# A change to a kernel

A Trainium2 kernel in raw Bass. Each change is traced through the code before it is run; then its result is given, and at the end why.

## The inputs

From the reference program:

~~~python
kernel_name = 'mk_early_fusion_d2_tok_img512_r4_6f2d3e'
~~~

The reference program's inputs, by name, type and shape:

~~~text
x: float32 [32, 1, 128, 128]
txt: float32 [32, 77, 128]
L0_tok_W1_w: float32 [128, 256]
L0_tok_W1_b: float32 [128]
L0_tok_W1_sw: float32 [128, 256]
L0_tok_W1_sb: float32 [128]
L0_tok_W2_w: float32 [128, 256]
L0_tok_W2_b: float32 [128]
L0_tok_W2_sw: float32 [128, 256]
L0_tok_W2_sb: float32 [128]
L0_tok_W3_w: float32 [128, 128]
L0_tok_W3_b: float32 [128]
L0_tok_eps_in1: float32 [256]
L0_tok_eps_out1: float32 [128]
L0_tok_eps_in2: float32 [256]
L0_tok_eps_out2: float32 [128]
L0_attn_w_qkv: float32 [384, 128]
L0_attn_w_proj: float32 [128, 128]
L0_attn_b_proj: float32 [128]
L0_ffn_gfc1_w: float32 [128, 128]
L0_ffn_gfc1_b: float32 [128]
L0_ffn_gfc2_w: float32 [8, 128]
L0_ffn_gfc2_b: float32 [8]
L0_ffn_W1: float32 [512, 128]
L0_ffn_b1: float32 [512]
L0_ffn_W2: float32 [128, 512]
L0_ffn_b2: float32 [128]
L0_ffn_ln_g: float32 [128]
L0_ffn_ln_b: float32 [128]
L0_ffn_tv_W1: float32 [8, 512, 128]
L0_ffn_tv_b1: float32 [8, 512]
L0_ffn_tv_W2: float32 [8, 128, 512]
L0_ffn_tv_b2: float32 [8, 128]
L0_ffn_tv_ln_g: float32 [8, 128]
L0_ffn_tv_ln_b: float32 [8, 128]
L1_attn_Wq: float32 [128, 128]
L1_attn_bq: float32 [128]
L1_attn_Wk: float32 [128, 128]
L1_attn_bk: float32 [128]
L1_attn_Wv: float32 [128, 128]
L1_attn_bv: float32 [128]
L1_attn_Wp: float32 [128, 128]
L1_attn_bp: float32 [128]
L1_ffn_gate_w: float32 [8, 128]
L1_ffn_biases: float32 [8]
L1_ffn_w1: float32 [8, 128, 256]
L1_ffn_w3: float32 [8, 128, 256]
L1_ffn_w2: float32 [8, 256, 128]
L1_ffn_sw1: float32 [128, 256]
L1_ffn_sw3: float32 [128, 256]
L1_ffn_sw2: float32 [256, 128]
~~~

## The kernel

This version passes the check below. Parts that the changes do not touch are left out, as marked.

~~~python
from contextlib import ExitStack
import concourse.bass as bass
from concourse import mybir
P = 128
B, NP_, NT, D = 32, 64, 77, 128
# ... lines 6 to 11 stand in the diff
NSUB = CH // SUB
H, HD = 8, 16
HT = H * NTAIL
E = 8
HID = 256
M = 384
MS = M // P
SPLIT = [0, 9, 18, 26, 32]
# ... lines 20 to 36 left out
F = 512
# ... lines 38 to 44 left out
AX = mybir.AxisListType.X
F32 = mybir.dt.float32
F32R = mybir.dt.float32r
CONST = {}
_at = 0
for _name, _n in (("ident", 128), ("centre", 128), ("average", 128), ("pos", NP_), ("jmask", 8),
                  ("hmask", H), ("even", 1), ("odd", 1), ("pair", 64), ("vmask", 128), ("tmask", HT), ("dsel", NTAIL), ("rep", 72),
# ... lines 52 to 56 left out
VECS = ["W1_b", "W1_sb", "W2_b", "W2_sb", "eps_out1", "eps_out2", "W3_b", "b_proj", "gfc1_b",
        "ln_g", "ln_b", "bq", "bk", "bv", "bp", "b1n", "b2n", "eo1", "eo2", "lng", "lnb", "bpn",
        "eps", "tmp0", "tmp1", "bqe", "bqo"]
VEC = {n: i for i, n in enumerate(VECS)}
SLOT = {n: i for i, n in enumerate(["W3", "gfc1", "proj", "v0", "Wq", "Wk", "Wv", "Wp",
# ... lines 62 to 69 stand in the diff
         "aux_set", "table", "ranks", "counts", "r_mm", "r_x", "r_tmm", "r_tx", "ranks_in", "bn", "mv_ready", "ln_rows", "rs_ready"]
NORMS = ["ln1", "ln2", "lnf", "lna"]
def is_known(u):
    return isinstance(u, int)
def reuse(eng, sem, u, depth):
    if is_known(u):
        if u >= depth:
            eng.wait_ge(sem, u - depth + 1)
    else:
        eng.wait_ge(sem, u - depth + 1)
def reuse3(eng, sem, u):
    if not is_known(u) or u >= 2:
        eng.wait_ge(sem, u * 3 - 3)
def at_least(eng, sem, value):
    if not is_known(value) or value > 0:
        eng.wait_ge(sem, value)
def run_steps(eng, units, lag, body, head):
    total = units + lag
    rounds = (units - head) // 2
    for t in range(head):
        body(t, t % 2)
    with eng.Fori(0, rounds) as i:
        for r in range(2):
            body(i * 2 + (head + r), r)
    for t in range(head + 2 * rounds, total):
        body(t, t % 2)
def moe_steps(eng, body):
    last = NSH + RT - 1
    def at(g):
# ... lines 99 to 112 left out
def runs(c):
    found = []
    for i in range(MS * c, MS * c + MS):
# ... lines 116 to 118 left out
        elif found and found[-1][2] is not None:
            at, n, u, _ = found[-1]
# ... lines 121 to 131 left out
def live(t, k, units):
    return not is_known(t) or 0 <= t - k < units
def early_fusion(nc, x, txt, tok, attn0, ffn, attn1, moe, const, out):
    xs = nc.dram_tensor("rows_by_expert", (WHERE * M, RW), F32, kind="Internal").ap()
    yt = nc.dram_tensor("rows_by_token", (1 + 2 * HOMES + 2 * M, D), F32, kind="Internal").ap()
    with ExitStack() as ctx:
# ... lines 138 to 145 left out
        def S(name):
            if name not in sems:
                sems[name] = ctx.enter_context(nc.semaphore(name))
            return sems[name]
        ps = [ctx.enter_context(nc.psum_tensor(f"ps{i}", [P, 512], F32)) for i in range(2)]
        ps3a = ctx.enter_context(nc.psum_tensor("ps3a", [P, 3, 512], F32))
        ps3b = ctx.enter_context(nc.psum_tensor("ps3b", [P, 3, 512], F32))
        bank = [ps[0][:, :], ps[1][:, :]] + [ps3a[:, i, :] for i in range(3)] + [ps3b[:, i, :] for i in range(3)]
        hT = sb("hT", [P, T])
        xn = sb("xn", [P, T])
# ... lines 156 to 158 left out
        pq = sb("pq", [P, 2, P])
        early = ctx.enter_context(ExitStack())
        arena = sb("arena", [P, B * FW + B * F], scope=early)
        def C(name, rows=P):
            a, n = CONST[name]
            return cst[0:rows, a:a + n]
        def V(name, rows=P):
            return vec[0:rows, VEC[name]:VEC[name] + 1]
        def W(name):
            return wT[:, SLOT[name], :]
        used = [0]
        def take(n):
            a = used[0]
            used[0] += n
            assert used[0] <= arena.shape[1], used[0]
            return arena[:, a:a + n]
        ident = C("ident")
        xp = take(2 * 2048).rearrange("p (t r w c) -> p t r w c", t=2, r=16, w=8)
        xq = take(2 * 2048).rearrange("p (t w n) -> p t w n", t=2, w=8)
        xT = take(2 * 2048).rearrange("p (k n) -> p k n", k=2)
        wN = take(len(SLOT) * P).rearrange("p (s c) -> p s c", s=len(SLOT))
        wqk = take(2 * P).rearrange("p (s c) -> p s c", s=2)
        txn = take(B * D).rearrange("p (b d) -> p b d", b=B)
        sw = take(2 * 256).rearrange("p (k n) -> p k n", k=2)
        wraw = take(2 * 256).rearrange("p (k n) -> p k n", k=2)
        ei = take(2 * 256).rearrange("p (k n) -> p k n", k=2)
        ea = take(2 * 256).rearrange("p (k n) -> p k n", k=2)
        mish = take(2 * 5 * 512).rearrange("p (a k n) -> p a k n", a=2, k=5)
# ... lines 187 to 198 stand in the diff
        tvc = sb("tvc", [P, 2, 1024], scope=early)
        tvb = sb("tvb", [E + 1, F + D], scope=early)
        g9 = sb("g9", [E + 1, B + 1], scope=early)
        gblk = sb("gblk", [P, 8, B], scope=early)
        gcol = sb("gcol", [72, B], scope=early)
# ... lines 204 to 212 left out
        ln_early = wst[:, :, :].rearrange("p k n -> p (k n)")[:, 0:4 * CH].rearrange("p (k n) -> p k n", k=4)
# ... lines 214 to 217 left out
        ln_late = sb("ln_late", [P, 4, CH])
# ... lines 219 to 284 left out
        GB_, UB_, YB, XB, RB = (0, 2), (1, 3), 4, 5, 6
        def expert(part, kind, e, k):
            at = (HI13, LO13)[part] + kind * HID + k * P if kind < 2 else (HI2, LO2)[part] + k * P
            return wparts[:, e, at:at + P]
        def kind_part(part, kind):
            at = (HI13, LO13)[part] + kind * HID if kind < 2 else (HI2, LO2)[part]
            return wparts[:, :, at:at + HID]
        def raw_kind(kind):
            return wraw_e[:, kind * (E + 1) * HID:(kind + 1) * (E + 1) * HID].rearrange("p (e h) -> p e h", e=E + 1)
        def chunk(buf, c, n=CH):
            return buf[:, bass.ds(c * n, n)]
        def sample(buf, b):
            return buf[:, bass.ds(b * N, N)]
# ... lines 298 to 303 stand in the diff
            if w == 0:
                return w1m[:, :, 0:F].rearrange("p b (j g) -> p g j b", j=8)[:, bass.ds(c * 8 + 2 * s, 2)]
            v = w2m[:, :, :].rearrange("p b (k j g) -> p g k j b", k=4, j=8)
            return v[:, bass.ds(c * 2 + s // 2, 1), 2 * (s % 2):2 * (s % 2) + 2].rearrange("p a k j b -> p (a k) j b")
# ... lines 308 to 312 left out
        for t in range(2):
            for k in range(2):
                for half in range(2):
                    turns.append((f"x{t}", [(xq[:, t, 4 * half + i, k * P:(k + 1) * P], P) for i in range(4)],
                                  xT[:, k, t * 1024:(t + 1) * 1024].rearrange("p (q w) -> p w q", w=8)[:, 4 * half:4 * half + 4, :], P))
            for g in ((2, 0), (1, 3))[t]:
                rows = P if g < 3 else E
                turns.append(("noisy" if g == 2 else "natural", [(wN[0:rows, 4 * g + i, :], rows) for i in range(4)],
                              wT[:, 4 * g:4 * g + 4, 0:rows], rows))
        for g in range(8):
            turns.append(("text", [(txn[0:NT, 4 * g + i, :], NT) for i in range(4)],
                          hT[:, 4 * g * N:(4 * g + 4) * N].rearrange("p (b n) -> p b n", n=N)[:, :, NP_:N], NT))
# ... lines 325 to 327 left out
        def _(sp):
            first = CONST["tri"][0]
            sp.dma_start(cst[:, 0:first], const[:, 0:first]).then_inc(S("const_in"), 16)
            for k, n in enumerate(("1", "2")):
                sp.dma_start(ei[:, k, :], tok[f"eps_in{n}"].unsqueeze(0).to_broadcast([P, 256])).then_inc(S("noise_in"), 16)
                sp.dma_start(V(f"eps_out{n}"), tok[f"eps_out{n}"].unsqueeze(1)).then_inc(S("noise_in"), 16)
# ... lines 334 to 337 left out
            for k, n in enumerate(("1", "2")):
                sp.dma_start(sw[:, k, :], tok[f"W{n}_sw"]).then_inc(S("noisew_in"), 16)
                sp.dma_start(wraw[:, k, :], tok[f"W{n}_w"]).then_inc(S("noisew_in"), 16)
                sp.dma_start(V(f"W{n}_sb"), tok[f"W{n}_sb"].unsqueeze(1)).then_inc(S("noisew_in"), 16)
                sp.dma_start(V(f"W{n}_b"), tok[f"W{n}_b"].unsqueeze(1)).then_inc(S("noisew_in"), 16)
# ... lines 343 to 349 left out
            sp.dma_start(V("W3_b"), tok["W3_b"].unsqueeze(1)).then_inc(S("w3b_in"), 16)
# ... lines 351 to 353 left out
            for n, a in {"b_proj": attn0["b_proj"], "gfc1_b": ffn["gfc1_b"], "ln_g": ffn["ln_g"],
                         "ln_b": ffn["ln_b"], "bq": attn1["bq"], "bk": attn1["bk"], "bv": attn1["bv"], "bp": attn1["bp"]}.items():
                sp.dma_start(V(n), a.unsqueeze(1)).then_inc(S("vec_in"), 16)
# ... lines 357 to 365 left out
            for w, (tv, base) in enumerate((("tv_W1", "W1"), ("tv_W2", "W2"))):
                tvr = ffn[tv].rearrange("e (j g) c -> (e j) (g c)", j=8)
                bsr = ffn[base].rearrange("(j g) c -> j (g c)", j=8)
                def load(n, r):
                    for half in range(2):
                        if not (is_known(n) and n == 0):
                            sp.wait_ge(S("mg_low"), n * 8 + (4 * r + 2 * half - 6))
                        at, cols = (n * 2 + (r - 8 * w)) * 1024 + 512 * half, slice(512 * half, 512 * half + 512)
# ... lines 374 to 395 left out
            rows = xs.rearrange("(t p s) c -> t p s c", p=P, s=MS)
# ... lines 397 to 442 left out
            for c, (i0, n, u0, g) in enumerate(PARTS):
                if g is not None:
                    sp.wait_ge(S("o_done"), c + 1)
                    for v in range(SPLIT[g], SPLIT[g + 1]):
                        a = NTAIL * (v - SPLIT[g])
                        sp.dma_start(out[v, P:N], ysum[a:a + NTAIL, 1, i0 + n - 1]).then_inc(S("tails_stored"), 16)
            sp.wait_ge(S("tails_stored"), 16 * B)
        def by_sample(buf):
            return buf[:, :].rearrange("p (u n) -> p u n", n=N)
        def kept(u, n=1):
            return by_sample(hT)[:, u:u + n, 0:P]
        def row1(u):
            return by_sample(xn)[:, u, 0:RW]
        def ln_pe(pe, name):
            done = NCH * NORMS.index(name)
            ln_a = ln_early if name in ("ln1", "ln2") else ln_late
            src = xn if name == "lnf" else hT
            follows = name == "lna"
            def body(t, r):
                if live(t, 0, NCH):
# ... lines 463 to 477 stand in the diff
                    if t >= 3 or follows:
                        pe.wait_ge(S("ln_var_read"), t + (done - 2))
                    pe.matmul(bank[4 + q % 2][:, 0:CH], C("average"), ln_a[:, q, :], start=True, stop=True).then_inc(S("ln_var"), 1)
            for t in range(NCH + 1):
                body(t, t % 4)
        def ln_act(act, name):
            done = NCH * NORMS.index(name)
            ln_a = ln_early if name in ("ln1", "ln2") else ln_late
            follows = name == "lna"
            for t in range(NCH + 2):
                if live(t, 0, NCH):
# ... lines 489 to 495 stand in the diff
                    act.activation(ln_a[:, q, :], ln_a[:, q, :], ACT.Exp, scale=-0.5).then_inc(S("ln_rs"), 1)
                if live(t, 1, NCH):
                    q = (t - 1) % 4
                    act.wait_ge(S("ln_var"), t + done)
                    act.activation(ln_a[:, q, :], bank[4 + q % 2][:, 0:CH], ACT.Ln, bias=V("eps")).then_inc(S("ln_var_read"), 1)
        def ln_dve(dve, name):
            done = NCH * NORMS.index(name)
            ln_a = ln_early if name in ("ln1", "ln2") else ln_late
# ... lines 504 to 506 left out
            def body(t, r):
                if name == "lnf" and t in (5, 8):
                    high_part(t // 8)
                if name == "lna" and t == 0:
# ... lines 511 to 519 stand in the diff
                body(t, t % 4)
        @block.gpsimd
        def _(pool):
            pool.memset(V("eps"), LN_EPS).then_inc(S("eps_set"), 1)
            pool.memset(g9[:, B:B + 1], 1.0).then_inc(S("g9_ones"), 1)
            for c in range(4):
                pool.wait_ge(S("tok_n"), c + 1)
                pool.tensor_tensor(mish[:, c % 2, 4, :], mish[:, c % 2, 0, :], mish[:, c % 2, 2, :], ALU.mult).then_inc(S("tok_p"), 1)
            meet(pool, "ln1")
# ... lines 529 to 543 stand in the diff
                        pool.wait_ge(S("mg_high"), n * 8 + (4 * r + s + 1))
                        pool.tensor_tensor(mg_low[:, s, :], tvc[:, r, s * 256:(s + 1) * 256],
                                           mg_high[:, s, :].bitcast(F32), ALU.subtract).then_inc(S("mg_low"), 1)
            pool.wait_ge(S("mg_act"), 32)
            pool.wait_ge(S("mg_dve"), 32)
            def stage_w(t, r):
                reuse(pool, S("f_y"), t, 2)
                pool.tensor_copy(wst[:, r, F:2 * F], w2m[:, bass.ds(t, 1), :].rearrange("p a f -> p (a f)")).then_inc(S("f_w2"), 1)
            run_steps(pool, B, 0, stage_w, 2)
# ... lines 553 to 565 left out
            pool.tensor_copy(xr2[:, :, D + 1], C("row2")).then_inc(S("rows_set"), 1)
            for g in range(NG):
                i = SPLIT[g + 1] + g
                pool.tensor_copy(x1_t[:, g, D + 1:RW], C("row1")[:, i:i + 1]).then_inc(S("rows_set"), 1)
# ... lines 570 to 574 left out
            pool.wait_ge(S("lnf_added"), NCH)
            pool.tensor_copy(htail[:, :].rearrange("p (u n) -> p u n", n=NTAIL), by_sample(hT)[:, :, P:N]).then_inc(S("htail_set"), 1)
            normed(pool, "lna", NCH)
            def repeat_tail(u):
                reuse(pool, S("b_tl_done"), u, 2)
                pool.tensor_copy(b_xt[:, u % 2, :].rearrange("p (h n) -> p h n", h=H),
                                 xn[:, u * N + P:(u + 1) * N].unsqueeze(1).to_broadcast([P, H, NTAIL])).then_inc(S("b_xt_set"), 1)
            def masked_tail(u):
                pool.wait_ge(S("b_qk_ready"), u + 1)
                reuse(pool, S("b_st_done"), u, 2)
                pool.tensor_tensor(b_qm[:, u % 2, :].rearrange("p (a e n) -> p a e n", a=4, e=2),
                                   b_q[:, u % 2, :, P:N].unsqueeze(1).to_broadcast([P, 4, 2, NTAIL]),
                                   C("hmask").rearrange("p (a e) -> p a e", a=4).unsqueeze(3).to_broadcast([P, 4, 2, NTAIL]), ALU.mult).then_inc(S("b_qm_ready"), 1)
            def tail_keys(u):
# ... lines 589 to 592 left out
                pool.tensor_tensor(b_tt[0:HT, r, :].rearrange("p (h n) -> p h n", h=H), b_e[0:HT, r, 8, P:N].unsqueeze(1).to_broadcast([HT, H, NTAIL]),
                                   C("tmask", HT).rearrange("p (h n) -> p h n", h=H), ALU.mult).then_inc(S("b_tk_ready"), 1)
            def keep_tail(u):
                pool.wait_ge(S("b_o_ready"), u + 1)
                pool.tensor_copy(otail[:, u * NTAIL:(u + 1) * NTAIL], b_o[:, u % 2, P:N]).then_inc(S("otail_set"), 1)
            def normed_rows(i, src, dst, rows):
                pool.tensor_scalar(dst[:, 0:D], src, m_mv[0:rows, i, 0:1], m_rs[0:rows, i:i + 1], ALU.subtract, ALU.mult).then_inc(S("x1_set"), 1)
# ... lines 600 to 606 left out
            def make_rows(g, i):
                dst, src, rows = rows_of(g, i)
# ... lines 609 to 614 left out
            def scatter(g, i):
                src, _, rows = rows_of(g, i)
# ... lines 617 to 659 left out
        def _(pe):
            pe.wait_ge(S("const_in"), 16)
            pe.wait_ge(S("psum_zero"), 8)
            def turn(units):
                for u in units:
                    kind, srcs, _, rows = turns[u]
# ... lines 666 to 677 left out
                    for i, (src, rows) in enumerate(srcs):
                        mm = pe.transpose(bank[5 + u % 3][:, i * rows:(i + 1) * rows], src, ident[0:rows, 0:rows])
                    mm.then_inc(S("turned"), 1)
            def product(c, j):
                for k in range(2):
                    mm = pe.matmul(bank[2 * (c % 2) + j], W(("n1", "n2")[j] + "ab"[k]), xT[:, k, 512 * c:512 * c + 512], start=k == 0, stop=k == 1)
# ... lines 684 to 692 left out
            def project(c):
# ... lines 694 to 696 left out
                pe.matmul(bank[4], W("W3"), tokx[:, c % 2, :], start=True, stop=True).then_inc(S("tok_y"), 1)
# ... lines 698 to 717 left out
            pe.matmul(bank[5][:, 0:P], wqk[:, 0, :], wqk[:, 1, :], start=True, stop=True)
            pe.matmul(bank[5][:, P:2 * P], wN[:, SLOT["v0"], :], W("proj"), start=True, stop=True)
            pe.wait_ge(S("wp_scaled"), 1)
            pe.matmul(bank[5][:, 2 * P:2 * P + 1], W("Wp"), V("bv"), start=True, stop=True).then_inc(S("wprod"), 1)
# ... lines 722 to 762 stand in the diff
                    normed(pe, "ln2", 9 + t)
                reuse(pe, S("gh_done"), t, 4)
                pe.matmul(bank[t % 4][:, 0:GB], W("gfc1"), chunk(xn, t, GB), start=True, stop=True).then_inc(S("gh_mm"), 1)
            pe.wait_ge(S("gh_sum"), B // 2)
            pe.matmul(bank[4][0:E, 0:B], W("gfc2")[:, 0:E], ghm[:, :], start=True, stop=True).then_inc(S("g_mm"), 1)
            pe.wait_ge(S("g9_ready"), 2)
            pe.matmul(bank[5][0:72, 0:B], C("rep", E + 1), g9[:, 0:B], start=True, stop=True).then_inc(S("grep_mm"), 1)
            pe.wait_ge(S("tvb_in"), 64)
            for k in range(5):
                mm = pe.matmul(bank[6][:, k * B:(k + 1) * B], tvb[:, k * P:(k + 1) * P], g9[:, 0:B], start=True, stop=True, skip_group_check=True)
            mm.then_inc(S("bm_mm"), 1)
            pe.wait_ge(S("gblk_ready"), 1)
            def merge(n, r):
                for s in range(4):
                    pe.wait_ge(S("mg_low"), n * 8 + (4 * r + s + 1))
                    if not (is_known(n) and n == 0):
                        pe.wait_ge(S("mg_act" if s % 2 == 0 else "mg_dve"), n * 4 + (2 * r + s // 2 - 3))
                    for k in range(2):
                        dst, at = bank[4 * r + s][:, k * 256:(k + 1) * 256], slice(k * P, (k + 1) * P)
                        pe.matmul(dst, mg_high[:, s, at], gb_high[:, :], start=True, stop=False, skip_group_check=True)
                        pe.matmul(dst, mg_high[:, s, at], gb_low[:, :], start=False, stop=False, skip_group_check=True)
                        mm = pe.matmul(dst, mg_low[:, s, at], gb_high[:, :], start=False, stop=True, skip_group_check=True)
                    mm.then_inc(S("mg_mm"), 1)
# ... lines 786 to 793 left out
            def ffn_step(t, r):
                if live(t, 0, B):
# ... lines 796 to 798 left out
                    for k in range(4):
                        mm = pe.matmul(bank[2 * r + k // 2][:, (k % 2) * N:(k % 2) * N + N], wst[:, r, k * P:(k + 1) * P],
                                       sample(xn, t), start=True, stop=True, skip_group_check=True)
                    mm.then_inc(S("f_mm"), 1)
                if live(t, 1, B):
# ... lines 804 to 808 left out
                    for k in range(4):
                        mm = pe.matmul(bank[4 + q][:, 0:N], wst[:, q, F + k * P:F + (k + 1) * P], hbuf[:, q, k, :],
                                       start=k == 0, stop=k == 3)
                    mm.then_inc(S("f_y"), 1)
# ... lines 813 to 818 left out
            def kept_tails(g):
# ... lines 820 to 823 left out
                m, at = tail_rows(g), slice(NTAIL * SPLIT[g], NTAIL * SPLIT[g + 1])
# ... lines 825 to 830 left out
            def attn1_step(t):
# ... lines 832 to 849 left out
                if live(t, 4, B):
# ... lines 851 to 853 left out
                    for at, left in ((0, b_v[:, r]), (N, None)):
                        for e in range(2):
                            for i in range(4):
                                rows = slice(32 * i, 32 * i + 32)
# ... lines 858 to 861 left out
                if live(t, 0, B) or live(t, 3, B):
                    at_least(pe, S("b_et_dve"), min(t - 2, B))
                    if live(t, 0, B):
# ... lines 865 to 872 left out
                        mm = pe.matmul(bank[0][:, N:2 * N], W("Wk"), xs_, start=True, stop=True, skip_group_check=True)
                    if live(t, 3, B):
                        u = t - 3
                        mm = pe.matmul(bank[0][:, 2 * N:2 * N + P], xn[:, u * N:u * N + P], W("Wv"), start=True, stop=True, skip_group_check=True)
                    mm.then_inc(S("b_qkv_done"), 1)
                if live(t, 1, B):
                    pe.wait_ge(S("b_qk_ready"), t)
                    for h in (0, 2, 1, 3, 4, 6, 5, 7):
# ... lines 881 to 883 left out
                        rows = slice(32 * i, 32 * i + 32)
                        mm = pe.matmul(bank[2 + i][:, e * N:e * N + N], b_q[rows, q, e, 0:P], b_k[rows, q, :], start=True, stop=True, skip_group_check=True)
                        if h == 7:
                            pe.wait_ge(S("b_qm_ready"), t)
                            mm = pe.matmul(bank[5][0:HT, 2 * N:3 * N], b_qm[:, q, :], b_k[:, q, :], start=True, stop=True, skip_group_check=True)
# ... lines 889 to 891 left out
                if live(t, 2, B):
# ... lines 893 to 896 left out
                    for h in range(H):
                        mm = pe.transpose(bank[6 + h // 4][:, (h % 4) * P:(h % 4) * P + P], b_e[:, r, h, 0:P], ident)
# ... lines 899 to 952 left out
            def turn_in(g, q):
                at_least(pe, S("x_lo"), g)
                if is_known(g) and g < NSH:
                    pe.wait_ge(S("x1_set"), MS * g + MS)
                    for at, n, u, k in runs(g):
                        for s in range(n):
                            src = x1_t[:, k, 0:D] if u is None else row1(u + s)[:, 0:D]
                            mm = pe.transpose(bank[XB][:, (at + s) * P:(at + s + 1) * P], src, ident)
                else:
                    at_least(pe, S(f"xrow_in{q}"), 8 * (g - NSH - q) + 16)
                    for s in range(MS):
                        mm = pe.transpose(bank[XB][:, s * P:(s + 1) * P], xrow[:, q, s, 0:D], ident)
                mm.then_inc(S("x_tp"), 1)
            def turn_out(g, q):
                at_least(pe, S("y_taken"), g + 1)
                at_least(pe, S("yrow"), g)
                for s in range(MS):
                    mm = pe.transpose(bank[RB][:, s * P:(s + 1) * P], yT[:, q, s * P:(s + 1) * P], ident)
# ... lines 971 to 991 left out
        def _(act):
            act.wait_ge(S("noise_in"), 64)
            act.activation(ea[:, :, :], ei[:, :, :], ACT.Abs).then_inc(S("f_abs"), 1)
            act.activation(V("tmp0"), V("eps_out1"), ACT.Abs).then_inc(S("f_abs"), 1)
            act.activation(V("tmp1"), V("eps_out2"), ACT.Abs).then_inc(S("f_abs"), 1)
            act.activation(ei[:, :, :], ei[:, :, :], ACT.Sign).then_inc(S("f_sign"), 1)
            act.activation(V("eps_out1"), V("eps_out1"), ACT.Sign).then_inc(S("f_sign"), 1)
            act.activation(V("eps_out2"), V("eps_out2"), ACT.Sign).then_inc(S("f_sign"), 1)
# ... lines 1000 to 1002 left out
            act.activation(V("eo1"), V("tmp0"), ACT.Sqrt).then_inc(S("f_sqrt"), 1)
            act.activation(V("eo2"), V("tmp1"), ACT.Sqrt).then_inc(S("f_sqrt"), 1)
            act.preload_act_table_set("natural_log_exp_and_others")
            def turned(units):
                for u in units:
                    kind, srcs, dst, rows = turns[u]
                    act.wait_ge(S("turned"), u + 1)
                    act.copy(dst, bank[5 + u % 3][:, 0:len(srcs) * rows].rearrange("p (a b) -> p a b", a=len(srcs))).then_inc(S("turned_out"), 1)
            def gate_bias(c):
# ... lines 1012 to 1014 left out
                act.activation(mish[:, c % 2, 0, :], bank[2 * (c % 2)], ACT.Identity, bias=V("b1n")).then_inc(S("tok_gb"), 1)
            def gate_exp(c):
                act.wait_ge(S("tok_m"), c + 1)
                act.activation(mish[:, c % 2, 1, :], mish[:, c % 2, 1, :], ACT.Exp).then_inc(S("tok_e"), 1)
# ... lines 1019 to 1030 left out
            turned(TEXT[4:8])
            gate_exp(3)
            act.wait_ge(S("wprod"), 1)
            act.activation(pq[:, 0, :], bank[5][:, 0:P], ACT.Copy, scale=D ** -0.5)
            act.copy(pq[:, 1, :], bank[5][:, P:2 * P])
# ... lines 1036 to 1059 stand in the diff
                reuse(act, S("gh_sum"), t, 4)
                act.activation(gate_hidden(t).rearrange("p a n -> p (a n)"), bank[t % 4][:, 0:GB], ACT.Relu, bias=V("gfc1_b")).then_inc(S("gh_done"), 1)
            for w in range(2):
                with act.Fori(4 * w, 4 * w + 4) as n:
                    for r in range(2):
                        for s in (0, 2):
                            act.wait_ge(S("mg_mm"), n * 8 + (4 * r + s + 1))
                            act.copy(merged_dst(w, n * 2 + (r - 8 * w), s),
# ... lines 1068 to 1071 left out
            def ffn_step(t, r):
                if live(t, 0, B):
                    reuse(act, S("f_mm"), t, 2)
                    act.copy(wst[:, r, 0:F], w1m[:, bass.ds(t, 1), 0:F].rearrange("p a f -> p (a f)")).then_inc(S("f_w1"), 1)
                if live(t, 1, B):
                    q = (r - 1) % 2
                    act.wait_ge(S("f_mm"), t)
                    reuse(act, S("f_y"), t - 1, 2)
                    act.activation(hbuf[:, q, 0, :], bank[2 * q][:, 0:N], ACT.Relu, bias=merged_bias(t - 1, 0))
                    act.activation(hbuf[:, q, 1, :], bank[2 * q][:, N:2 * N], ACT.Relu, bias=merged_bias(t - 1, 1)).then_inc(S("f_h_act"), 1)
# ... lines 1082 to 1086 left out
            def attn1_step(t):
                r, q = t % 2, (t - 1) % 2
                if live(t, 0, B) or live(t, 3, B):
                    act.wait_ge(S("b_qkv_done"), t + 1)
                    if live(t, 0, B):
# ... lines 1092 to 1094 left out
                        act.activation(b_k[:, r, :], bank[0][:, N:2 * N], ACT.Identity, bias=V("bk")).then_inc(S("b_qk_ready"), 1)
# ... lines 1096 to 1141 left out
            def split_x(g, q):
                src, n = bank[XB][:, 0:M], M
# ... lines 1144 to 1175 left out
        def _(dve):
# ... lines 1177 to 1185 left out
            dve.tensor_tensor(V("eo1"), V("eo1"), V("eps_out1"), ALU.mult).then_inc(S("n_f"), 1)
            dve.tensor_tensor(V("eo2"), V("eo2"), V("eps_out2"), ALU.mult).then_inc(S("n_f"), 1)
            dve.wait_ge(S("n_f"), 3)
            for k in range(2):
                dve.scalar_tensor_tensor(ea[:, k, :], ei[:, k, :], V(f"eo{k + 1}"), sw[:, k, :], ALU.mult, ALU.mult).then_inc(S("n_sw"), 1)
                dve.tensor_scalar(V(f"b{k + 1}n"), V(f"W{k + 1}_sb"), V(f"eo{k + 1}"), V(f"W{k + 1}_b"), ALU.mult, ALU.add).then_inc(S("n_b"), 1)
# ... lines 1192 to 1200 left out
            def to_stream(c):
                dve.wait_ge(S("tok_y"), c + 1)
                dve.scalar_tensor_tensor(hT[:, 8 * c * N:(8 * c + 8) * N].rearrange("p (b n) -> p b n", n=N)[:, :, 0:NP_],
                                         bank[4].rearrange("p (b n) -> p b n", n=NP_), V("W3_b"),
                                         C("pos").unsqueeze(1).to_broadcast([P, 8, NP_]), ALU.add, ALU.add).then_inc(S("tok_h"), 1)
            dve.wait_ge(S("w3b_in"), 16)
            clamp(0)
            for c in range(4):
# ... lines 1209 to 1214 left out
                dve.reciprocal(m[:, 3, :], m[:, 3, :]).then_inc(S("tok_r"), 1)
# ... lines 1216 to 1224 left out
                dve.scalar_tensor_tensor(tokx[:, c % 2, :], bank[2 * (c % 2) + 1], V("b2n"), m[:, 4, :], ALU.add, ALU.mult).then_inc(S("tok_x"), 1)
                if c == 1:
                    dve.wait_ge(S("turned_out"), len(X0) + len(X1))
                    dve.tensor_scalar(W("Wp"), W("Wp"), D ** -0.5, None, ALU.mult).then_inc(S("wp_scaled"), 1)
            dve.wait_ge(S("vec_in"), 16 * 10)
            for k, (v, n) in enumerate((("ln_g", "lng"), ("ln_b", "lnb"))):
                dve.tensor_scalar(tvln[:, k, :], W("tvg" if k == 0 else "tvs")[:, 0:E], V(v), None, ALU.subtract).then_inc(S("ln_d"), 1)
                dve.wait_ge(S("ln_d"), 3 * k + 1)
                dve.tensor_reduce(V(n), tvln[:, k, :], AX, ALU.add).then_inc(S("ln_d"), 1)
                dve.wait_ge(S("ln_d"), 3 * k + 2)
                dve.tensor_scalar(V(n), V(n), LN_MERGE, V(v), ALU.mult, ALU.add).then_inc(S("ln_d"), 1)
# ... lines 1236 to 1262 stand in the diff
                dve.tensor_reduce(ghm[:, 2 * t:2 * t + 2], gate_hidden(t), AX, ALU.add).then_inc(S("gh_sum"), 1)
            dve.wait_ge(S("g9_in"), 16)
            dve.wait_ge(S("g_mm"), 1)
            dve.memset(g9[:, 0:B], 1.0).then_inc(S("g9_ready"), 1)
# ... lines 1267 to 1271 left out
            dve.tensor_tensor(gblk[0:72, :, :], gcol[:, :].unsqueeze(1).to_broadcast([72, 8, B]),
                              C("jmask", 72).unsqueeze(2).to_broadcast([72, 8, B]), ALU.mult).then_inc(S("gblk_set"), 1)
# ... lines 1274 to 1286 left out
            def take(w, n, r, s):
                dve.wait_ge(S("mg_mm"), n * 8 + (4 * r + s + 1))
                dve.tensor_copy(merged_dst(w, n * 2 + (r - 8 * w), s),
                                bank[4 * r + s].rearrange("p (g j b) -> p g j b", g=2, j=8)).then_inc(S("mg_dve"), 1)
# ... lines 1291 to 1306 left out
            def ffn_step(t, r):
# ... lines 1308 to 1313 left out
                if live(t, 1, B):
                    q = (r - 1) % 2
                    dve.wait_ge(S("f_y"), t)
                    dve.scalar_tensor_tensor(sample(xn, t - 1), bank[4 + q][:, 0:N], merged_bias(t - 1, 4), sample(xn, t - 1), ALU.add, ALU.add).then_inc(S("f_res"), 1)
# ... lines 1318 to 1347 left out
            def choose(g):
# ... lines 1349 to 1409 left out
                for n in range(4):
                    src, dst = m_c[n % 2], m_c[1 - n % 2]
# ... lines 1412 to 1555 left out
                done(dve.tensor_tensor(m_b[:, :, :], tiles.unsqueeze(1).to_broadcast([P, E, E]), C("before").rearrange("p (a b) -> p a b", a=E), ALU.mult))
# ... lines 1557 to 1671 left out
def shape_constants(np):
    c = np.zeros((P, NCONST), np.float32)
    def put(name, a):
        at, n = CONST[name]
# ... lines 1676 to 1731 left out
~~~

## The check

Each version is built for the chip and then run in the instruction-level simulator with its race detector on. The run must end, and the outputs must be finite and agree with the reference within bounds. A version can fail by a data race, a semaphore race, a deadlock, NaN or inf, wrong values, a read of memory that it has not written, or a refusal by the build. The simulator fills memory that was never written with NaN and refuses most reads of bytes that still belong to an earlier tile.

## Change 1, to the kernel above

~~~diff
--- before.py
+++ after.py
@@ -6,6 +6,9 @@
 N = NP_ + NT
 T = B * N
 NTAIL = N - P
+Q = 4
+NQ = B // Q
+NW = P + 32
 CH = 376
 NCH = T // CH
 SUB = 94
@@ -62,8 +65,8 @@
                                     "n1a", "n1b", "n2a", "n2b", "gfc2", "gate", "tvg", "tvs"])}
 MEETINGS = ["ln1", "lnf"]
 ONCE = ["tok_n", "tok_p", "tok_g", "tok_v", "tok_h", "tok_y", "tok_gb", "tok_e", "tok_x", "tok_m", "tok_d", "tok_r", "tok_q",
-        "a_x_ready", "a_v_done", "a_u_done", "a_s_done", "a_t_done", "a_o_done", "a_u_ready", "a_v_ready", "a_e_ready",
-        "a_a_ready", "a_m_ready", "a_t_ready", "a_pads", "a_r", "a_h",
+        "a_x_ready", "a_v_done", "a_u_done", "a_s_done", "a_t_done", "a_tt_done", "a_o_done", "a_u_ready", "a_v_ready", "a_e_ready",
+        "a_a_ready", "a_m_ready", "a_t_ready", "a_tt_ready", "a_pads", "a_r", "a_h",
         "gh_done", "gh_mm", "gh_sum", "mg_high", "mg_low", "mg_act", "mg_dve", "mg_mm", "turned", "turned_out", "noisy"]
 AGAIN = ["ug", "uu", "silu", "prod", "h_hi", "h_lo", "dn", "y_taken", "x_hi", "x_lo", "x_tp", "y_tp", "yrow", "homes", "homei_set",
          "scattered", "y_out0", "y_out1", "w13_in0", "w13_in1", "w2_in0", "w2_in1", "xrow_in0", "xrow_in1", "o_done", "y_pair", "y_odd",
@@ -187,12 +190,15 @@
         tokx = take(2 * 512).rearrange("p (k n) -> p k n", k=2)
         tvln = sb("tvln", [P, 2, E], scope=early)
         used[0] = 0
-        a_u = take(2 * 2 * P).rearrange("p (k n) -> p k n", k=2)
-        a_x = take(2 * 2 * P).rearrange("p (k n) -> p k n", k=2)
-        a_v = take(2 * 2 * P).rearrange("p (k m n) -> p k m n", k=2, m=2)
-        a_e = take(2 * 2 * 2 * P).rearrange("p (k m n) -> p k m n", k=2, m=2)
-        a_t = take(2 * 2 * N).rearrange("p (k m n) -> p k m n", k=2, m=2)
-        a_m = take(2 * 6).rearrange("p (k m) -> p k m", k=2)
+        a_u = take(2 * Q * NW).rearrange("p (k j n) -> p k j n", k=2, j=Q)
+        a_xt = take(2 * P).rearrange("p (k j n) -> p k j n", k=2, j=Q)
+        a_v = take(2 * Q * P).rearrange("p (k j n) -> p k j n", k=2, j=Q)
+        a_e = take(2 * (Q + 1) * NW).rearrange("p (k j n) -> p k j n", k=2, j=Q + 1)
+        a_tt = take(2 * P).rearrange("p (k j n) -> p k j n", k=2, j=Q)
+        a_tk = take(2 * P).rearrange("p (k j n) -> p k j n", k=2, j=Q)
+        a_t = take(2 * Q * N).rearrange("p (k j n) -> p k j n", k=2, j=Q)
+        a_tv = take(2 * 3 * P).rearrange("p (k m n) -> p k m n", k=2, m=3)
+        a_m = take(2 * 3 * (Q + 1)).rearrange("p (k m) -> p k m", k=2)
         used[0] = 0
         w1m = take(B * FW).rearrange("p (b f) -> p b f", b=B)
         w2m = take(B * F).rearrange("p (b f) -> p b f", b=B)
@@ -298,6 +304,8 @@
         def meet(eng, phase):
             eng.drain().then_inc(S("engines_met"), 1)
             eng.wait_ge(S("engines_met"), 5 * (MEETINGS.index(phase) + 1))
+        def centred(name, t):
+            return bank[(6, 7, 0, 1)[t % 4] if name == "ln1" else t % 4][:, 0:CH]
         def normed(eng, name, chunks):
             eng.wait_ge(S("ln_out"), NCH * NORMS.index(name) + chunks)
         def merged_dst(w, c, s):
@@ -463,15 +471,13 @@
                     if t >= 4 or follows:
                         pe.wait_ge(S("ln_out"), t + (done - 3))
                     if name == "ln2" and t == 0:
-                        pe.wait_ge(S("a_u_ready"), B)
-                        pe.wait_ge(S("a_h"), -(-CH // N))
+                        pe.wait_ge(S("a_e_ready"), (Q + 1) * NQ)
+                        pe.wait_ge(S("a_h"), 2)
                     if name == "ln2" and t == 1:
-                        pe.wait_ge(S("a_e_ready"), B)
-                        pe.wait_ge(S("a_t_ready"), B)
-                        pe.wait_ge(S("a_h"), B)
+                        pe.wait_ge(S("a_h"), 2 * NQ)
                     if follows:
                         pe.wait_ge(S("lnf_added"), t + 1)
-                    pe.matmul(bank[r][:, 0:CH], C("centre"), chunk(src, t), start=True, stop=True).then_inc(S("ln_cen"), 1)
+                    pe.matmul(centred(name, t), C("centre"), chunk(src, t), start=True, stop=True).then_inc(S("ln_cen"), 1)
                 if live(t, 1, NCH):
                     q = (r - 1) % 4
                     pe.wait_ge(S("ln_sq"), t + done)
@@ -489,7 +495,7 @@
                     act.wait_ge(S("ln_cen"), t + (done + 1))
                     if t >= 4 or follows:
                         act.wait_ge(S("ln_out"), t + (done - 3))
-                    act.activation(ln_a[:, t % 4, :], bank[t % 4][:, 0:CH], ACT.Square).then_inc(S("ln_sq"), 1)
+                    act.activation(ln_a[:, t % 4, :], centred(name, t), ACT.Square).then_inc(S("ln_sq"), 1)
                 if live(t, 2, NCH):
                     q = (t - 2) % 4
                     act.wait_ge(S("ln_var_read"), t + (done - 1))
@@ -511,9 +517,9 @@
                     high_part(2)
                 dve.wait_ge(S("ln_rs"), t + (done + 1))
                 if name != "lnf":
-                    dve.tensor_tensor(chunk(xn, t), bank[r][:, 0:CH], ln_a[:, r, :], ALU.mult).then_inc(S("ln_out"), 1)
+                    dve.tensor_tensor(chunk(xn, t), centred(name, t), ln_a[:, r, :], ALU.mult).then_inc(S("ln_out"), 1)
                 else:
-                    dve.scalar_tensor_tensor(chunk(xn, t), bank[r][:, 0:CH], V("lng"), ln_a[:, r, :], ALU.mult, ALU.mult).then_inc(S("ln_out"), 1)
+                    dve.scalar_tensor_tensor(chunk(xn, t), centred(name, t), V("lng"), ln_a[:, r, :], ALU.mult, ALU.mult).then_inc(S("ln_out"), 1)
                     dve.wait_ge(S("ln_out"), t + (done + 1))
                     dve.scalar_tensor_tensor(chunk(hT, t), chunk(xn, t), V("lnb"), chunk(hT, t), ALU.add, ALU.add).then_inc(S("lnf_added"), 1)
             for t in range(NCH):
@@ -529,15 +535,15 @@
             pool.memset(tvc[64:P, :, :], 0.0).then_inc(S("tvc_zero"), 1)
             pool.memset(gblk[64:P, :, :], 0.0).then_inc(S("tvc_zero"), 1)
             pool.wait_ge(S("tvc_zero"), 2)
-            pool.memset(a_u[:, :, N:], 0.0).then_inc(S("a_pads"), 1)
-            pool.memset(a_x[:, :, N:], 0.0).then_inc(S("a_pads"), 1)
-            pool.memset(a_e[:, :, :, :], 0.0).then_inc(S("a_pads"), 1)
-            pool.memset(a_m[:, :, :], 1.0).then_inc(S("a_pads"), 1)
+            pool.memset(a_u[:, :, :, N:], 0.0).then_inc(S("a_pads"), 1)
+            pool.memset(a_e[:, :, :, N:], 0.0).then_inc(S("a_pads"), 1)
+            pool.memset(a_xt[:, :, :, :], 0.0).then_inc(S("a_pads"), 1)
+            pool.wait_ge(S("a_pads"), 3)
             normed(pool, "ln1", NCH)
-            def stage0(t, r):
-                reuse(pool, S("a_v_done"), t, 2)
-                pool.tensor_copy(a_x[:, r, 0:N], sample(xn, t)).then_inc(S("a_x_ready"), 1)
-            run_steps(pool, B, 0, stage0, 2)
+            for u in range(NQ):
+                if u >= 2:
+                    pool.wait_ge(S("a_tt_done"), u - 1)
+                pool.tensor_copy(a_xt[:, u % 2, :, 0:NTAIL], by_sample(xn)[:, Q * u:Q * u + Q, P:N]).then_inc(S("a_x_ready"), 1)
             with pool.Fori(0, 8) as n:
                 for r in range(2):
                     for s in range(4):
@@ -722,41 +728,84 @@
             project(3)
             meet(pe, "ln1")
             ln_pe(pe, "ln1")
-            normed(pe, "ln1", 9)
-            pe.wait_ge(S("a_pads"), 4)
-            def attn0_step(t, r):
-                q = (r - 1) % 2
-                if live(t, 0, B):
-                    reuse(pe, S("a_u_ready"), t, 1)
-                    pe.matmul(bank[0][:, 0:N], pq[:, 0, :], sample(xn, t), start=True, stop=True).then_inc(S("a_u_done"), 1)
-                if live(t, 3, B):
-                    pe.wait_ge(S("a_a_ready"), t - 2)
-                    reuse(pe, S("a_t_ready"), t - 3, 2)
-                    for i, (m, at) in enumerate(((0, 0), (1, 0), (0, P), (1, P))):
-                        mm = pe.transpose(bank[5 + q][:, i * P:(i + 1) * P], a_e[:, q, m, at:at + P], ident)
-                    mm.then_inc(S("a_t_done"), 1)
-                if live(t, 1, B):
-                    if is_known(t) and t == 1:
-                        normed(pe, "ln1", NCH)
-                    pe.wait_ge(S("a_u_ready"), t)
-                    reuse(pe, S("a_e_ready"), t - 1, 2)
-                    sc = bank[1 + q]
-                    pe.matmul(sc[:, 0:N], a_u[:, q, 0:P], sample(xn, t - 1), start=True, stop=True)
-                    pe.matmul(sc[:, N:2 * N], a_u[:, q, P:], sample(xn, t - 1), start=True, stop=True, skip_group_check=True).then_inc(S("a_s_done"), 1)
-                if live(t, 3, B):
-                    pe.wait_ge(S("a_x_ready"), t - 2)
-                    reuse(pe, S("a_v_ready"), t - 3, 1)
-                    pe.matmul(bank[7][:, 0:P], a_x[:, q, 0:P], pq[:, 1, :], start=True, stop=True)
-                    pe.matmul(bank[7][:, P:2 * P], a_x[:, q, P:], pq[:, 1, :], start=True, stop=True, skip_group_check=True).then_inc(S("a_v_done"), 1)
-                if live(t, 4, B):
-                    pe.wait_ge(S("a_v_ready"), t - 3)
-                    pe.wait_ge(S("a_t_ready"), t - 3)
-                    reuse(pe, S("a_h"), t - 4, 2)
-                    o = bank[3 + r][:, 0:N]
-                    pe.matmul(o, W("v0"), sample(xn, t - 4), start=True, stop=False)
-                    pe.matmul(o, a_v[:, r, 0, :], a_t[:, r, 0, :], start=False, stop=False)
-                    pe.matmul(o, a_v[:, r, 1, :], a_t[:, r, 1, :], start=False, stop=True).then_inc(S("a_o_done"), 1)
-            run_steps(pe, B, 4, attn0_step, 6)
+            pe.wait_ge(S("a_pads"), 3)
+            def attn0_scores(u):
+                q = u % 2
+                pe.wait_ge(S("a_u_ready"), u + 1)
+                if u == 0:
+                    normed(pe, "ln1", NCH)
+                for j in range(Q):
+                    if u and j == 0:
+                        pe.wait_ge(S("a_e_ready"), (Q + 1) * (u - 1) + 2)
+                    if u and j == 2:
+                        pe.wait_ge(S("a_e_ready"), (Q + 1) * u)
+                    mm = pe.matmul(bank[j // 2][:, j % 2 * N:j % 2 * N + N], a_u[:, q, j, 0:P], sample(xn, Q * u + j), start=True, stop=True, skip_group_check=True)
+                    if j == 1:
+                        mm.then_inc(S("a_s_done"), 1)
+                for j in range(Q):
+                    mm = pe.matmul(bank[1][32 * j:32 * j + 32, 2 * N:3 * N], a_u[:, q, j, P:NW], sample(xn, Q * u + j), start=True, stop=True, skip_group_check=True)
+                mm.then_inc(S("a_s_done"), 1)
+            def attn0_values(u):
+                if u:
+                    pe.wait_ge(S("a_t_ready"), u)
+                for j in range(Q):
+                    at = (Q * u + j) * N
+                    mm = pe.matmul(bank[6][:, j * P:(j + 1) * P], xn[:, at:at + P], pq[:, 1, :], start=True, stop=True, skip_group_check=True)
+                mm.then_inc(S("a_v_done"), 1)
+            def attn0_queries(u):
+                if u < 4:
+                    normed(pe, "ln1", min(NCH, -(-Q * (u + 1) * N // CH)))
+                if u >= 4:
+                    pe.wait_ge(S("a_h"), 2 * (u - 3))
+                for j in range(Q):
+                    if u == 0 and j == 2:
+                        pe.wait_ge(S("ln_var_read"), NCH)
+                    mm = pe.matmul(bank[2 + j][:, 0:N], pq[:, 0, :], sample(xn, Q * u + j), start=True, stop=True)
+                    if j >= 2:
+                        mm.then_inc(S("a_u_done"), 1)
+            def attn0_turn(u):
+                q = u % 2
+                pe.wait_ge(S("a_v_ready"), u + 1)
+                pe.wait_ge(S("a_a_ready"), 4 * u + 1)
+                for j in range(Q):
+                    mm = pe.transpose(bank[6][:, j * P:(j + 1) * P], a_e[:, q, j, 0:P], ident)
+                mm.then_inc(S("a_t_done"), 1)
+                pe.wait_ge(S("a_a_ready"), 4 * u + 4)
+                pe.wait_ge(S("a_x_ready"), u + 1)
+                if u:
+                    pe.wait_ge(S("a_tt_ready"), 2 * u)
+                pe.transpose(bank[7][:, 0:P], a_e[:, q, Q, 0:P], ident)
+                pe.transpose(bank[7][:, P:2 * P], a_tk[:, q], ident)
+                pe.transpose(bank[7][:, 2 * P:3 * P], a_tt[:, q], ident)
+                pe.matmul(bank[7][:, 3 * P:], a_xt[:, q], pq[:, 1, :], start=True, stop=True, skip_group_check=True).then_inc(S("a_tt_done"), 1)
+            def attn0_result(u):
+                q = u % 2
+                pe.wait_ge(S("a_t_ready"), u + 1)
+                pe.wait_ge(S("a_tt_ready"), 2 * u + 2)
+                if u + 3 < NQ:
+                    pe.wait_ge(S("a_u_ready"), u + 4)
+                for j in range(Q):
+                    o = bank[2 + j][:, 0:N]
+                    pe.matmul(o, W("v0"), sample(xn, Q * u + j), start=True, stop=False, skip_group_check=True)
+                    pe.matmul(o, a_v[:, q, j, :], a_t[:, q, j, :], start=False, stop=False, skip_group_check=True)
+                for j in range(Q):
+                    rows = slice(32 * j, 32 * j + 32)
+                    pe.matmul(bank[2 + j][:, 0:P], a_tv[rows, q, 2, :], a_tv[rows, q, 0, :], start=False, stop=False, skip_group_check=True)
+                for j in range(Q):
+                    rows = slice(32 * j, 32 * j + 32)
+                    mm = pe.matmul(bank[2 + j][:, P:N], a_tv[rows, q, 2, :], a_tv[rows, q, 1, 32 * j:32 * j + NTAIL], start=False, stop=True, skip_group_check=True)
+                mm.then_inc(S("a_o_done"), 1)
+            for t in range(NQ + 3):
+                if 0 <= t - 1 < NQ:
+                    attn0_scores(t - 1)
+                if 0 <= t - 2 < NQ:
+                    attn0_values(t - 2)
+                if t < NQ:
+                    attn0_queries(t)
+                if 0 <= t - 2 < NQ:
+                    attn0_turn(t - 2)
+                if t >= 3:
+                    attn0_result(t - 3)
             ln_pe(pe, "ln2")
             for t in range(B // 2):
                 if t < 4:
@@ -1036,24 +1085,37 @@
             act.activation(V("bpn"), bank[5][:, 2 * P:2 * P + 1], ACT.Identity, bias=V("bp"))
             meet(act, "ln1")
             ln_act(act, "ln1")
-            act.wait_ge(S("a_pads"), 4)
-            def attn0_step(t, r):
-                if live(t, 0, B):
-                    act.wait_ge(S("a_u_done"), t + 1)
-                    reuse(act, S("a_s_done"), t, 2)
-                    act.copy(a_u[:, r, 0:N], bank[0][:, 0:N]).then_inc(S("a_u_ready"), 1)
-                if live(t, 3, B):
-                    act.wait_ge(S("a_v_done"), t - 2)
-                    reuse(act, S("a_o_done"), t - 3, 2)
-                    act.copy(a_v[:, (r - 3) % 2].rearrange("p m n -> p (m n)"), bank[7][:, 0:2 * P]).then_inc(S("a_v_ready"), 1)
-                if live(t, 1, B):
-                    q = (r - 1) % 2
-                    act.wait_ge(S("a_m_ready"), t)
-                    reuse(act, S("a_t_done"), t - 1, 2)
-                    act.activation(a_e[:, q, 0, 0:N], bank[1 + q][:, 0:N], ACT.Exp, bias=a_m[:, q, 0:1], accum_out=a_m[:, q, 2:3])
-                    act.activation(a_e[0:NTAIL, q, 1, 0:N], bank[1 + q][0:NTAIL, N:2 * N], ACT.Exp, bias=a_m[0:NTAIL, q, 1:2],
-                                   accum_out=a_m[0:NTAIL, q, 3:4]).then_inc(S("a_e_ready"), 1)
-            run_steps(act, B, 3, attn0_step, 4)
+            act.wait_ge(S("a_pads"), 3)
+            def attn0_values(u):
+                act.wait_ge(S("a_v_done"), u + 1)
+                if u >= 2:
+                    act.wait_ge(S("a_o_done"), u - 1)
+                act.copy(a_v[:, u % 2].rearrange("p j n -> p (j n)"), bank[6]).then_inc(S("a_v_ready"), 1)
+            def attn0_queries(u):
+                if u >= 2:
+                    act.wait_ge(S("a_s_done"), 2 * (u - 1))
+                act.wait_ge(S("a_u_done"), 2 * u + 1)
+                act.copy(a_u[:, u % 2, 0:3, 0:N], ps3a[:, :, 0:N])
+                act.wait_ge(S("a_u_done"), 2 * u + 2)
+                act.copy(a_u[:, u % 2, 3, 0:N], bank[5][:, 0:N]).then_inc(S("a_u_ready"), 1)
+            def attn0_exps(u):
+                q = u % 2
+                if u >= 2:
+                    act.wait_ge(S("a_t_done"), u - 1)
+                    act.wait_ge(S("a_tt_done"), u - 1)
+                for j in range(Q + 1):
+                    if j in (0, 2):
+                        act.wait_ge(S("a_m_ready"), 2 * u + 1 + j // 2)
+                    at = (j - j // 2 * 2 if j < Q else 2) * N
+                    act.activation(a_e[:, q, j, 0:N], bank[0 if j < 2 else 1][:, at:at + N], ACT.Exp, bias=a_m[:, q, j:j + 1],
+                                   accum_out=a_m[:, q, Q + 1 + j:Q + 2 + j]).then_inc(S("a_e_ready"), 1)
+            for t in range(NQ + 2):
+                if t >= 2:
+                    attn0_values(t - 2)
+                if t < NQ:
+                    attn0_queries(t)
+                if 0 <= t - 1 < NQ:
+                    attn0_exps(t - 1)
             ln_act(act, "ln2")
             for t in range(B // 2):
                 act.wait_ge(S("gh_mm"), t + 1)
@@ -1236,27 +1298,46 @@
             to_stream(3)
             meet(dve, "ln1")
             ln_dve(dve, "ln1")
-            def attn0_step(t, r):
-                if live(t, 2, B):
-                    dve.wait_ge(S("a_e_ready"), t - 1)
-                    dve.reciprocal(a_m[:, r, 4:6], a_m[:, r, 2:4]).then_inc(S("a_r"), 1)
-                    dve.wait_ge(S("a_r"), t - 1)
-                    dve.tensor_scalar(a_e[:, r, 0, 0:N], a_e[:, r, 0, 0:N], a_m[:, r, 4:5], None, ALU.mult)
-                    dve.tensor_scalar(a_e[0:NTAIL, r, 1, 0:N], a_e[0:NTAIL, r, 1, 0:N], a_m[0:NTAIL, r, 5:6], None, ALU.mult).then_inc(S("a_a_ready"), 1)
-                if live(t, 1, B):
-                    q = (r - 1) % 2
-                    dve.wait_ge(S("a_s_done"), t)
-                    reuse(dve, S("a_e_ready"), t - 1, 2)
-                    dve.tensor_reduce(a_m[:, q, 0:2], bank[1 + q][:, 0:2 * N].rearrange("p (a n) -> p a n", a=2), AX, ALU.max, negate=True).then_inc(S("a_m_ready"), 1)
-                if live(t, 3, B):
-                    q = (r - 3) % 2
-                    dve.wait_ge(S("a_t_done"), t - 2)
-                    reuse(dve, S("a_o_done"), t - 3, 2)
-                    dve.tensor_copy(a_t[:, q], bank[5 + q].rearrange("p (m n) -> p m n", m=2)[:, :, 0:N]).then_inc(S("a_t_ready"), 1)
-                if live(t, 4, B):
-                    dve.wait_ge(S("a_o_done"), t - 3)
-                    dve.scalar_tensor_tensor(sample(hT, t - 4), bank[3 + r][:, 0:N], V("b_proj"), sample(hT, t - 4), ALU.add, ALU.add).then_inc(S("a_h"), 1)
-            run_steps(dve, B, 4, attn0_step, 6)
+            def attn0_results(u):
+                dve.wait_ge(S("a_o_done"), u + 1)
+                for bnk, at, n in ((ps3a[:, :, 0:N], Q * u, 3), (ps3b[:, 0:1, 0:N], Q * u + 3, 1)):
+                    dve.scalar_tensor_tensor(by_sample(hT)[:, at:at + n, :], bnk, V("b_proj"), by_sample(hT)[:, at:at + n, :], ALU.add, ALU.add).then_inc(S("a_h"), 1)
+            def attn0_maxima(u, half):
+                dve.wait_ge(S("a_s_done"), 2 * u + 1 + half)
+                if u >= 2:
+                    dve.wait_ge(S("a_e_ready"), (Q + 1) * (u - 1))
+                n = 2 + half
+                dve.tensor_reduce(a_m[:, u % 2, 2 * half:2 * half + n], bank[half][:, 0:n * N].rearrange("p (a n) -> p a n", a=n),
+                                  AX, ALU.max, negate=True).then_inc(S("a_m_ready"), 1)
+            def attn0_turned(u):
+                q = u % 2
+                dve.wait_ge(S("a_t_done"), u + 1)
+                if u >= 2:
+                    dve.wait_ge(S("a_o_done"), u - 1)
+                dve.tensor_copy(a_t[:, q, :, 0:P], bank[6].rearrange("p (j n) -> p j n", j=Q)).then_inc(S("a_t_ready"), 1)
+                dve.wait_ge(S("a_tt_done"), u + 1)
+                dve.tensor_copy(a_t[:, q, :, P:N], bank[7][:, 0:P].rearrange("p (j n) -> p j n", j=Q)[:, :, 0:NTAIL]).then_inc(S("a_tt_ready"), 1)
+                dve.tensor_copy(a_tv[:, q].rearrange("p m n -> p (m n)"), bank[7][:, P:]).then_inc(S("a_tt_ready"), 1)
+            def attn0_shares(u):
+                q = u % 2
+                dve.wait_ge(S("a_e_ready"), (Q + 1) * (u + 1))
+                r = a_m[:, q, 2 * (Q + 1):]
+                dve.reciprocal(r, a_m[:, q, Q + 1:2 * (Q + 1)]).then_inc(S("a_r"), 1)
+                dve.wait_ge(S("a_r"), u + 1)
+                dve.tensor_tensor(a_e[:, q, 0:Q, 0:P], a_e[:, q, 0:Q, 0:P], r[:, 0:Q].unsqueeze(2).to_broadcast([P, Q, P]), ALU.mult).then_inc(S("a_a_ready"), 1)
+                dve.tensor_tensor(a_tk[:, q], a_e[:, q, 0:Q, P:NW], r[:, 0:Q].unsqueeze(2).to_broadcast([P, Q, 32]), ALU.mult).then_inc(S("a_a_ready"), 1)
+                dve.tensor_scalar(a_tt[:, q], a_e[:, q, Q, P:NW].unsqueeze(1).to_broadcast([P, Q, 32]), r[:, Q:Q + 1], None, ALU.mult).then_inc(S("a_a_ready"), 1)
+                dve.tensor_scalar(a_e[:, q, Q, 0:P], a_e[:, q, Q, 0:P], r[:, Q:Q + 1], None, ALU.mult).then_inc(S("a_a_ready"), 1)
+            for t in range(NQ + 4):
+                if t >= 4:
+                    attn0_results(t - 4)
+                if 0 <= t - 1 < NQ:
+                    attn0_maxima(t - 1, 0)
+                    attn0_maxima(t - 1, 1)
+                if 0 <= t - 2 < NQ:
+                    attn0_turned(t - 2)
+                if 0 <= t - 1 < NQ:
+                    attn0_shares(t - 1)
             ln_dve(dve, "ln2")
             for t in range(B // 2):
                 dve.wait_ge(S("gh_done"), t + 1)
~~~

### Trace

1. Hunks, in order.
- Constants: Q=4, NQ=8, NW=160, with N=141, NTAIL=13, T=4512, NCH=12.
- Semaphore names `a_tt_done` and `a_tt_ready` are added.
- Arena views change: `a_u`, `a_xt`, `a_v`, `a_e`, `a_tt`, `a_tk`, `a_t`, `a_tv`, `a_m`.
- `centred`: ln1 uses banks 6, 7, 0, 1; the other norms use t%4. `ln_pe`, `ln_act` and `ln_dve` follow it, and the ln2 entry waits change.
- Pool: pads, and `a_xt` copies in place of `a_x`.
- PE: scores in banks 0-1, queries and results in banks 2-5, values and turns in bank 6, tail turns in bank 7.
- ACT: values, queries, exps.
- DVE: results, maxima, turned, shares.

2. Arena. The words are 1280+256+1024+1600+256+256+1128+768+30 = 6598, far below B*FW + B*F with F=512, so there is room. `a_m` has 15 columns per slot: maxima 0-4, sums 5-9, reciprocals 10-14. `r = a_m[:, q, 2 * (Q + 1):]` starts at 10, which agrees.

3. Are pads read before they are written? `a_u[..., N:]`, `a_e[..., N:]` and all of `a_xt` are set by Pool. ACT and PE wait `a_pads` 3, and Pool waits it before its own copies. ACT writes columns 0:141 of `a_u` and `a_e`; `a_xt` receives 13 of 32 columns per sample. The 19 pad query rows have zero scores, so their exponentials stay finite. Closed.

4. Layernorm banks. Chunk t=10 of ln1 uses bank 0 and t=11 uses bank 1. `attn0_scores(0)` waits `normed(pe, "ln1", NCH)`, so these are read out. `attn0_queries(0)` takes banks 2 and 3 first, which ln1 no longer uses, and waits `ln_var_read` 12 before j=2 takes bank 4. Bank 6 is first written by `attn0_values(0)` after `scores(0)`. Earlier use ends at the meeting. At ln2, t=0 waits `a_e_ready` 40 and `a_h` 2 (samples 0-3 cover 376 columns), and t=1 waits `a_h` 16 before banks 1 to 5 are touched. Closed.

5. Scores, u=0, 1, 7. `a_s_done` reaches 2u+1 after j=1 and 2u+2 after the tail matmuls. DVE waits exactly those. ACT waits `a_m_ready` 2u+1 for bank 0 and 2u+2 for bank 1, so the two readers of a bank do not meet. PE rewrites bank 0 after `a_e_ready` 5(u-1)+2 and bank 1 after 5u: 2 and 5 at u=1, 32 and 35 at u=7. Tail outputs lie at partitions 32j, legal column tiles. Offsets for j=0..4 are 0, 141, 0, 141, 282, matching the layout. Closed.

6. Bank 6 and bank 7. `attn0_values(u)` waits `a_t_ready` u, so `turned(u-1)` has read bank 6. The transposes into bank 6 wait `a_v_ready` u+1. Bank 7 waits `a_tt_ready` 2u, both DVE reads of the previous trip. Slots of `a_e`, `a_tk` and `a_tt` return through `a_t_done` and `a_tt_done` u-1 on ACT, and DVE's shares wait for the exps behind them. `a_t` and `a_tv` return through `a_o_done` u-1. Closed.

7. Numbers in the tail product. Bank 7 holds the turned tail queries, then `a_tk` with rows (j, key), then `a_tt`, then tail values. The last three become `a_tv` 0, 1, 2. Each result uses rows 32j of one sample for stationary and moving operands alike, and writes only bank 2+j, so different row tiles use different banks. The first v0 matmul covers 0:N with start, and later ones add into those columns. Closed.

8. Banks 2-5 serve queries and results. Early trip, PE t=4: `queries(4)` waits `a_h` 2, so `results(0)` has read them; `result(1)` then waits `a_u_ready` 5, so ACT has copied `queries(4)`. Last such trip, t=7: `queries(7)` waits `a_h` 8 (`results(3)`), and `result(4)` waits `a_u_ready` 8. Sound up to here.

9. What holds `result(5)` at t=8? There are no more queries, and `if u + 3 < NQ` is 8 < 8, false. Its own waits are `a_t_ready` 6 and `a_tt_ready` 12, both given by `turned(5)`. DVE's loop body runs results(t-4), maxima, turned(t-2), shares(t-1). So `turned(5)` is in DVE trip 7, while `results(4)`, which reads banks 2-5, opens DVE trip 8.

10. Does an earlier PE wait in trip 8 cover it? `scores(7)` waits `a_u_ready` 8 and `a_e_ready` 32 and 35: exps(6) needs maxima(6), DVE trip 7. `values(6)` waits `a_t_ready` 6. `turn(6)` waits `a_v_ready` 7 (ACT needs `a_v_done` 7 and `a_o_done` 5, both PE), `a_a_ready` 25 and 28 from shares(6), the end of DVE trip 7, `a_x_ready` 7 and `a_tt_ready` 12. None waits for `a_h` 9 or 10, nor for any DVE instruction from `results(4)` on.

11. So PE's `pe.matmul(o, W("v0"), ..., start=True, ...)` of `result(5)` into banks 2-5 is unordered with DVE's `scalar_tensor_tensor` reading `ps3a` and `ps3b` for `results(4)`. The same recurs: `result(6)` waits `turned(6)`, which follows `results(4)` but precedes `results(5)`; `result(7)` likewise leaves `results(6)` open. The Trainium skill's PSUM page says a TensorE write and a VectorE read of one bank and quadrant at once collide, and hardware does not arbitrate.

12. Cycles. DVE trip t needs PE result(t-4) from PE trip t-1; PE trip t needs shares and turned from DVE trip t-1; ACT's queries(t) precede exps(t-1) and need only PE trip t. No cycle appears.

13. Weighing: the missing order on banks 2-5 for u=5, 6, 7 exists on every schedule, whatever the timing. Wrong sums are possible only if the overlap happens. With the race detector on, a report of the unordered PSUM accesses is the forecast.

Verdict before the run: it fails with a data race (chance of passing: 4 in 100).

### Result

The version failed with a data race.

~~~text
PsumBankConflict: PSUM bank conflict (core 0): PE WRITE(ps3a) and the earlier DVE READ(ps3a) both use PSUM bank 2, partitions 0-31, and nothing orders them: the earlier instruction is DVE instruction #142 and engine PE is only synchronized with DVE instructions through #141.
Prior Instruction I-8160 : DVE TensorScalarPtr wait:S[a_o_done]>=5 out=[dt.float32@hT_set+2256:[[4512, 128], [1, 423]]] in=[dt.float32@ps3a_set:[[1536, 128], [512, 3], [1, 141]], dt.float32@vec_set+7:[[27, 128], [1, 1]], dt.float32@hT_set+2256:[[4512, 128], [1, 423]]] op0=AluOpType.add reverse0=False op1=AluOpType.add reverse1=False apply_transpose=False is_tensor_scalar_addr=False is_scalar_tensor_tensor=True is_tensor_tensor_scan=False negate_second_output=False  update:S[a_h]++1
Current Instruction I-2376 :  PE Matmult wait:S[a_tt_ready]>=12 out=[dt.float32@ps3a_set:[[1536, 128], [1, 141]]] in=[dt.float32@xn_set+2820:[[4512, 128], [1, 141]], dt.float32@wT_set+384:[[2048, 128], [1, 128]]] start_tensor_calc=True stop_tensor_calc=False tile_size=(128, 128) tile_position=(0, 0) 
~~~

## Trying a fix

Steps 9 to 11 found this fault. The DVE read waiting `a_o_done` 5 is `results(4)`; the PE write waiting `a_tt_ready` 12 is the first v0 matmul of `result(5)`, in bank 2. From `u` = 5 on, `attn0_result` must itself wait for `a_h` 2u.

~~~diff
--- before.py
+++ after.py
@@ -785,4 +785,6 @@
                 if u + 3 < NQ:
                     pe.wait_ge(S("a_u_ready"), u + 4)
+                else:
+                    pe.wait_ge(S("a_h"), 2 * u)
                 for j in range(Q):
                     o = bank[2 + j][:, 0:N]
~~~

The new waits are `a_h` 10, 12 and 14, each the last increment of `results(u - 1)`, so banks 2 to 5 are read before the next start. No cycle arises: `results(4)`, `(5)` and `(6)` need only PE trips 7, 8 and 9, while the waits stand at the end of trips 8, 9 and 10. The remaining risk is a second fault behind the first, in the second layernorm or in left-out lines. Chance of passing: 86 in 100.

The patched version passed the check.

The pass confirms that the `a_h` waits close the race at u=5, 6 and 7 and add no deadlock; the patched version was not run on a chip. The patch cures the fault. The cause's "must itself wait" is too strong, since a wait earlier in the same PE trip would also serve. The single wait gives up an overlap: banks 2 to 4 are free at `a_h` 2u - 1, and only bank 5 needs 2u.

## Why change 1 failed

The rule that decides is in the message and on the Trainium skill's PSUM page: a TensorE write and a VectorE read of one bank and quadrant must be kept apart, as an overlap raises `PSUM_COLLISION` and the read mostly returns wrong data. Before the change `reuse(pe, S("a_h"), t - 4, 2)` did so from `t` = 6 on, the first trip that reuses a result bank. On a chip nothing excludes the overlap: DVE goes from `attn0_shares(6)` to `results(4)` while PE has three transposes and one matmul left.

The trace in hindsight. The forecast was right. Steps 9 and 10 decided it and hold: 8 < 8 drops the wait, and every other PE wait of trip 8 reaches at most DVE trip 7. Step 11's further pairs, `result(6)` with `results(5)` and `result(7)` with `results(6)`, follow from the code but were not reached in the failing version, which stopped at the first; the patched version's `a_h` waits of 12 and 14 close them. Step 13's "only if the overlap happens" is too narrow if it means accesses at the same time: a matmul of `result(5)` that lands before `results(4)` reads also gives wrong values. Its pass also supports the trace's closings on deadlock, pads and the other banks under the simulator, though it settles nothing about a chip.

To carry over. When a software-pipelined loop relies on another stage's wait to free a PSUM bank, run the last trips by hand after that stage has ended, and find which remaining wait still covers the bank's last reader.
